# Gated scan layer followed by a tanh recurrent layer with residual sums

A Trainium2 kernel in raw Bass, and a series of changes to it. Each change is traced through the code, then its result is given.

The kernel splits 64 time steps into eight chunks of eight and keeps features on partitions, with x and most weights split into a high and a low float32r part for three-pass matmuls. The tensor queue transposes each chunk, forms two gates and a candidate in PSUM banks, and the activation, vector and gpsimd queues turn them into ratios, suffix products, prefix sums and the first layer's output x1, which is split again into x_hi and x_lo. The second layer is a recurrence: project_bias and project_product place a chunk's input products in four banks, step_part adds the recurrent product for each step, and tanh writes h_t. Even and odd chunks use different groups of four banks, and finished chunks are transposed back, all but the last through two banks of their group, and stored. All order between engines comes from explicit semaphore counts such as z_in_psum, h_ready, x1_ready and o_rows_ready.

## The inputs

The reference program's inputs, by name, type and shape:

~~~text
x: float32 [64, 64, 256]
cond_1024: float32 [64, 256]
L0_cond_W_f: float32 [256, 256]
L0_cond_b_f: float32 [256]
L0_cond_W_i: float32 [256, 256]
L0_cond_b_i: float32 [256]
L0_cond_W_h: float32 [256, 256]
L0_cond_b_h: float32 [256]
L1_cond_Wx: float32 [256, 256]
L1_cond_Wh: float32 [256, 256]
L1_cond_b: float32 [256]
~~~

## The kernel

This version passes the check below.

~~~python
from contextlib import ExitStack
import concourse.bass as bass
from concourse import mybir
F32 = mybir.dt.float32
F32R = mybir.dt.float32r
BF16 = mybir.dt.bfloat16
ALU = mybir.AluOpType
ACT = mybir.ActivationFunctionType
P = 128
B = 64
S = 64
D = 256
HALVES = D // P
T = 8
NCH = S // T
COLS = T * B
RING = 4
SUF = 3
EPS = 1e-8
WARM_UP = 9
def build(nc, x, cond, w_f, b_f, w_i, b_i, w_h, b_h, wx, wh, b_x, out):
    with ExitStack() as ctx:
        def sb(name, shape, dt=F32):
            return ctx.enter_context(nc.sbuf_tensor(name, shape, dt))
        def sem(name):
            return ctx.enter_context(nc.semaphore(name))
        x_rows = sb("x_rows", [P, 2, T // 2 * D])
        o_rows = x_rows
        d_first = x_rows[:, 0, :].rearrange("p (a c) -> p a c", a=2)
        x_hi = sb("x_hi", [P, NCH, HALVES, COLS], F32R)
        x_lo = sb("x_lo", [P, NCH, HALVES, COLS], F32R)
        r_d = sb("r_d", [P, NCH + 1, HALVES, COLS])
        q_s = sb("q_s", [P, NCH, HALVES, COLS])
        den = sb("den", [P, RING, HALVES, COLS])
        suf = sb("suf", [P, SUF, HALVES, COLS])
        h_t = sb("h_t", [P, 2, HALVES, COLS])
        w_rows = h_t[:, :, :, :].rearrange("p n a c -> p (n a c)")[:, 0:3 * HALVES * D]\
            .rearrange("p (g a d) -> p g a d", g=3, a=HALVES)
        wt_hi = sb("wt_hi", [P, 3, HALVES, D], F32R)
        wt_lo = sb("wt_lo", [P, 3, HALVES, D], F32R)
        wx_f = sb("wx_f", [P, HALVES, D])
        wx_hi = sb("wx_hi", [P, HALVES, D], F32R)
        wx_lo = sb("wx_lo", [P, HALVES, D], F32R)
        wh_f = sb("wh_f", [P, HALVES, D])
        cond_rows = sb("cond_rows", [B, D])
        bias = sb("bias", [P, 3, HALVES])
        bx_rows = sb("bx_rows", [3, D])
        bx_rest = sb("bx_rest", [3, D])
        bx_part = sb("bx_part", [3, D], BF16)
        bx_part2 = sb("bx_part2", [3, D], BF16)
        bx_3 = sb("bx_3", [3, D], BF16)
        ones = sb("ones", [3, COLS], BF16)
        ident = sb("ident", [P, P])
        eps_col = sb("eps_col", [P, 1])
        first = sb("first", [P, 1])
        ps = ctx.enter_context(nc.psum_tensor("ps", [P, 8, COLS], F32))
        XT, CAND = 4, 6
        WT, H0T, WARM = (0, 6, 7), 3, 2
        x_landed = [sem(f"x_landed{q}") for q in range(2)]
        w_landed = [sem(f"w_landed{g}") for g in range(3)]
        cond_landed = sem("cond_landed")
        wx_landed = sem("wx_landed")
        wh_landed = sem("wh_landed")
        bias_landed = sem("bias_landed")
        bx_landed = sem("bx_landed")
        zeroed = sem("zeroed")
        ident_ready = sem("ident_ready")
        wt_in_psum = sem("wt_in_psum")
        wt_hi_ready = sem("wt_hi_ready")
        wt_lo_ready = sem("wt_lo_ready")
        h0_ready = sem("h0_ready")
        bx_step = sem("bx_step")
        bx_ready = sem("bx_ready")
        xt_in_psum = sem("xt_in_psum")
        x_hi_ready = sem("x_hi_ready")
        x_lo_ready = sem("x_lo_ready")
        gate_in_psum = sem("gate_in_psum")
        gate_ready = sem("gate_ready")
        den_ready = sem("den_ready")
        ln_ready = sem("ln_ready")
        inv_ready = sem("inv_ready")
        u_ready = sem("u_ready")
        u_first_ready = sem("u_first_ready")
        r_ready = sem("r_ready")
        r_last_ready = sem("r_last_ready")
        ones_ready = sem("ones_ready")
        suf_steps = sem("suf_steps")
        i_inv_ready = sem("i_inv_ready")
        i_inv_second_ready = sem("i_inv_second_ready")
        q_ready = sem("q_ready")
        q_last_ready = sem("q_last_ready")
        cand_in_psum = sem("cand_in_psum")
        w_ready = [sem(f"w_ready{a}") for a in range(HALVES)]
        w_first_ready = sem("w_first_ready")
        w_second_ready = sem("w_second_ready")
        cand_moved = sem("cand_moved")
        w_moved_ready = sem("w_moved_ready")
        s_steps = sem("s_steps")
        d_steps = sem("d_steps")
        x_sum_ready = sem("x_sum_ready")
        xd_ready = sem("xd_ready")
        x1_ready = sem("x1_ready")
        x1_hi_ready = sem("x1_hi_ready")
        x1_lo_ready = sem("x1_lo_ready")
        z_in_psum = sem("z_in_psum")
        h_ready = sem("h_ready")
        o_ready = sem("o_ready")
        o_in_psum = sem("o_in_psum")
        o_rows_ready = sem("o_rows_ready")
        o_last_ready = sem("o_last_ready")
        o_last_in_psum = sem("o_last_in_psum")
        o_last_rows_ready = sem("o_last_rows_ready")
        o_stored = [sem(f"o_stored{q}") for q in range(2)]
        def chunk_rows(tensor, c):
            return tensor[:, c * T:(c + 1) * T, :].rearrange("b (j k) d -> j b (k d)", j=2)
        def cols(t, n=1):
            return slice(t * B, (t + n) * B)
        def half_cols(th):
            return cols(th * T // 2, T // 2)
        def d_of(c):
            return d_first if c == 0 else r_d[:, c + 1]
        def last_out_psum(k):
            at = k % 2 * D if k < 2 else 0
            return ps[:, 4 * (NCH % 2) + (2, 2, 3, 0)[k], at:at + D]
        def chunk_of(n):
            return NCH - 1 - n
        CAND_ORDER = [7, 6, 5, 0, 4, 3, 1, 2]
        CAND_BANK = [CAND, CAND, CAND, XT, 0, 2, CAND, 0]
        EARLY_AFTER = {2: 0, 4: 1, 6: 2}
        EARLY = len(EARLY_AFTER)
        def split_after(c):
            if c == 0:
                return {1: (0, 1), 5: (1, 0), 6: (1, 1)}
            if c == 1:
                return {4: (2, 0), 5: (2, 1)}
            if c == 2:
                return {0: (3, 0), 1: (3, 1), 6: (4, 0), 7: (4, 1)}
            return {5: (c + 2, 0), 6: (c + 2, 1)} if c + 2 < NCH else {}
        OUT_STEPS = [(), (5, 6), (2, 3), (4, 5)]
        TRANSPOSES = [[0] * 16,
                      [0] * 9 + [2] * 4 + [0] * 3,
                      [0] * 3 + [2] * 4 + [0] * 9,
                      [0] * 7 + [2] * 4 + [0] * 5]
        PIECES = [[0] * 16,
                  [0] * 13 + [9, 6, 9],
                  [0] * 7 + [3] * 6 + [2] * 3,
                  [0] + [2] * 6 + [0] * 4 + [3, 2, 3, 2, 2]]
        MOVED = {4: x_rows[:, 1, :].rearrange("p (a c) -> p a c", a=2), 3: h_t[:, 1], 2: den[:, RING - 1]}
        MOVED_ORDER = [4, 3, 2]
        USED_ORDER = [3, 2, 4]
        block = ctx.enter_context(nc.Block())
        @block.sync
        def _(sp):
            def load_x(n):
                for j in range(2):
                    sp.dma_start(x_rows[j * B:(j + 1) * B, n % 2, :], chunk_rows(x, chunk_of(n))[j])\
                        .then_inc(x_landed[n % 2], 16)
            load_x(0)
            for g, w in enumerate((w_f, w_i)):
                sp.dma_start(w_rows[:, g, :, :], w.rearrange("(a p) d -> p a d", p=P)).then_inc(w_landed[g], 16)
            load_x(1)
            sp.dma_start(w_rows[:, 2, :, :], w_h.rearrange("(a p) d -> p a d", p=P)).then_inc(w_landed[2], 16)
            sp.dma_start(cond_rows[:, :], cond).then_inc(cond_landed, 16)
            sp.dma_start(wx_f[:, :, :], wx.rearrange("(a p) d -> p a d", p=P)).then_inc(wx_landed, 16)
            sp.dma_start(wh_f[:, :, :], wh.rearrange("(a p) d -> p a d", p=P)).then_inc(wh_landed, 16)
            for n in range(2, NCH):
                sp.wait_ge(xt_in_psum, n - 1)
                load_x(n)
            for c in range(NCH - 1):
                sp.wait_ge(o_rows_ready, 2 * c + 2)
                for j in range(2):
                    sp.dma_start(chunk_rows(out, c)[j], o_rows[j * B:(j + 1) * B, c % 2, :])\
                        .then_inc(o_stored[c % 2], 16)
            sp.wait_ge(o_rows_ready, 2 * NCH - 1)
            for k, part in ((1, slice(0, 3 * D)), (2, slice(3 * D, 4 * D))):
                sp.wait_ge(o_last_rows_ready, k)
                for j in range(2):
                    sp.dma_start(chunk_rows(out, NCH - 1)[j][:, part],
                                 o_rows[j * B:(j + 1) * B, (NCH - 1) % 2, part]).then_inc(o_stored[1], 16)
            sp.wait_ge(o_stored[0], 32 * (NCH // 2))
            sp.wait_ge(o_stored[1], 32 * (NCH // 2 + 1))
        @block.gpsimd
        def _(pool):
            nc.gpsimd.memset(ident[:, :], 0.0).then_inc(zeroed, 1)
            pool.wait_ge(zeroed, 1)
            nc.gpsimd.affine_select(out=ident[:, :], in_=ident[:, :], compare_op=ALU.not_equal, fill=1.0,
                                    base=0, pattern=[[-1, P]], channel_multiplier=1).then_inc(ident_ready, 1)
            def i_by_den(n):
                pool.wait_ge(inv_ready, n + 1)
                nc.gpsimd.tensor_tensor(q_s[:, chunk_of(n)], q_s[:, chunk_of(n)], den[:, n % RING], ALU.mult)\
                    .then_inc(i_inv_ready, 1)
            def q_chunk(n):
                pool.wait_ge(i_inv_ready, n + 1)
                pool.wait_ge(suf_steps, HALVES * T * (n + 1))
                nc.gpsimd.tensor_tensor(q_s[:, chunk_of(n)], q_s[:, chunk_of(n)], suf[:, n % SUF], ALU.mult)\
                    .then_inc(q_ready, 1)
            def x_sum(c):
                pool.wait_ge(x_lo_ready, NCH)
                if c >= RING:
                    pool.wait_ge(o_ready, 2 * (c - RING) + 2)
                else:
                    if c < 2:
                        pool.wait_ge(i_inv_ready, NCH - RING + c + 1)
                    elif c == 2:
                        pool.wait_ge(i_inv_second_ready, 1)
                    else:
                        pool.wait_ge(i_inv_ready, NCH - 1)
                    if c < RING - 1:
                        pool.wait_ge(u_ready, NCH - RING + c + 1)
                    else:
                        pool.wait_ge(u_first_ready, 1)
                if c == RING - 1:
                    pool.wait_ge(w_moved_ready, USED_ORDER.index(2) + 1)
                nc.gpsimd.tensor_tensor(den[:, c % RING], x_hi[:, c].bitcast(F32), x_lo[:, c].bitcast(F32),
                                        ALU.add).then_inc(x_sum_ready, 1)
            def d_half(c, th):
                for t in range(th * T // 2, (th + 1) * T // 2):
                    if c or t:
                        pool.wait_ge(d_steps, T * c + t)
                    before = d_of(c)[:, :, cols(t - 1)] if t else d_of(c - 1)[:, :, cols(T - 1)]
                    nc.gpsimd.tensor_tensor(d_of(c)[:, :, cols(t)], d_of(c)[:, :, cols(t)], before, ALU.mult)\
                        .then_inc(d_steps, 1)
                pool.wait_ge(x_sum_ready, c + 1)
                pool.wait_ge(d_steps, T * c + (th + 1) * T // 2)
                nc.gpsimd.tensor_tensor(den[:, c % RING, :, half_cols(th)], den[:, c % RING, :, half_cols(th)],
                                        d_of(c)[:, :, half_cols(th)], ALU.add).then_inc(xd_ready, 1)
            def plus_eps(n):
                c = chunk_of(n)
                pool.wait_ge(suf_steps, HALVES * T * (n + 1))
                nc.gpsimd.tensor_scalar(r_d[:, c + 1], r_d[:, c + 1], 1.0, EPS, ALU.mult, ALU.add).then_inc(r_ready, 1)
            i_by_den(0)
            for n in range(NCH - 3):
                i_by_den(n + 1)
                q_chunk(n)
                plus_eps(n)
            x_sum(0)
            pool.wait_ge(inv_ready, NCH)
            nc.gpsimd.tensor_tensor(r_d[:, 1], r_d[:, 1], den[:, (NCH - 1) % RING], ALU.mult).then_inc(u_first_ready, 1)
            i_by_den(NCH - 1)
            pool.wait_ge(r_last_ready, 1)
            pool.wait_ge(h0_ready, 2)
            d_half(0, 0)
            d_half(0, 1)
            x_sum(1)
            pool.wait_ge(r_last_ready, 3)
            d_half(1, 0)
            d_half(1, 1)
            pool.wait_ge(r_ready, NCH - 3)
            for c in range(2, NCH):
                x_sum(c)
                d_half(c, 0)
                d_half(c, 1)
        @block.scalar
        def _(act):
            act.wait_ge(ones_ready, 1)
            nc.scalar.activation(first[:, :], first[:, :], ACT.Sigmoid)
            with nc.allow_non_contiguous_dma(reason="bias vectors of 1 KB"):
                for g, b in enumerate((b_f, b_i, b_h)):
                    act.dma_start(bias[:, g, :], b.rearrange("(a p) -> p a", p=P)).then_inc(bias_landed, 16)
            for j in range(3):
                act.dma_start(bx_rows[j:j + 1, :], b_x.rearrange("(a n) -> a n", a=1)).then_inc(bx_landed, 16)
            def split_x(n):
                act.wait_ge(xt_in_psum, n + 1)
                nc.scalar.activation(x_hi[:, chunk_of(n)], ps[:, XT:XT + 2], ACT.Copy).then_inc(x_hi_ready, 1)
            def split_w(g):
                act.wait_ge(wt_in_psum, g + 1)
                nc.scalar.activation(wt_hi[:, g], ps[:, WT[g]].rearrange("p (a h) -> p a h", a=HALVES), ACT.Copy)\
                    .then_inc(wt_hi_ready, 1)
            def sigmoids(n):
                c = chunk_of(n)
                for g in range(2):
                    for a in range(HALVES):
                        act.wait_ge(gate_in_psum, 4 * n + 2 * g + a + 1)
                        to = (r_d[:, c + 1, a], q_s[:, c, a])[g]
                        nc.scalar.activation(to, ps[:, 2 * g + a], ACT.Sigmoid, bias=bias[:, g, a:a + 1])\
                            .then_inc(gate_ready, 1)
            def inverses(n):
                nc.scalar.preload_act_table_set("natural_log_exp_and_others")
                for k in range(n, n + 2):
                    act.wait_ge(den_ready, k + 1)
                    nc.scalar.activation(den[:, k % RING], den[:, k % RING], ACT.Ln).then_inc(ln_ready, 1)
                    if k == n and n + 3 < NCH:
                        split_x(n + 3)
                for k in range(n, n + 2):
                    act.wait_ge(ln_ready, k + 1)
                    nc.scalar.activation(den[:, k % RING], den[:, k % RING], ACT.Exp, scale=-1.0)\
                        .then_inc(inv_ready, 1)
            split_w(0)
            split_x(0)
            split_w(1)
            split_w(2)
            act.wait_ge(wt_in_psum, 4)
            for a in range(HALVES):
                nc.scalar.activation(r_d[:, 0, a, cols(T - 1)], ps[:, H0T, cols(a)], ACT.Copy).then_inc(h0_ready, 1)
            act.wait_ge(wx_landed, 16)
            nc.scalar.activation(wx_hi[:, :, :], wx_f[:, :, :], ACT.Copy).then_inc(wt_hi_ready, 1)
            act.wait_ge(bias_landed, 48)
            split_x(1)
            for n in range(0, NCH, 2):
                sigmoids(n)
                if n + 2 < NCH:
                    split_x(n + 2)
                sigmoids(n + 1)
                inverses(n)
            def tanh(c, t):
                if c >= 2 and t == 0:
                    act.wait_ge(o_ready, 2 * (c - 1))
                if c == 1 and t == 0:
                    act.wait_ge(w_moved_ready, USED_ORDER.index(3) + 1)
                for a in range(HALVES):
                    act.wait_ge(z_in_psum, HALVES * (T * c + t) + a + 1)
                    nc.scalar.activation(h_t[:, c % 2, a, cols(t)],
                                         ps[:, 4 * (c % 2) + 2 * a + t % 2, cols(t // 2)], ACT.Tanh)\
                        .then_inc(h_ready, 1)
            def split_x1(c, th):
                act.wait_ge(x1_ready, 2 * c + th + 1)
                nc.scalar.activation(x_hi[:, c, :, half_cols(th)], den[:, c % RING, :, half_cols(th)], ACT.Copy)\
                    .then_inc(x1_hi_ready, 1)
            def out_rows(c, part):
                act.wait_ge(o_in_psum, T // 2 * c + 2 * part + 2)
                if c == 1 and part == 0:
                    act.wait_ge(w_moved_ready, USED_ORDER.index(4) + 1)
                if c >= 2 and part == 0:
                    act.wait_ge(o_stored[c % 2], 32 * (c // 2))
                nc.scalar.activation(o_rows[:, c % 2, 2 * part * D:2 * (part + 1) * D],
                                     ps[:, 4 * (c % 2) + part], ACT.Copy).then_inc(o_rows_ready, 1)
            def move_candidate(c):
                for a in range(HALVES):
                    m = CAND_ORDER.index(c)
                    act.wait_ge(cand_in_psum, 2 * m + a + 1)
                    nc.scalar.activation(MOVED[c][:, a], ps[:, CAND_BANK[m] + a], ACT.Identity,
                                         bias=bias[:, 2, a:a + 1]).then_inc(cand_moved, 1)
            def plus_eps(c):
                if c:
                    act.wait_ge(suf_steps, HALVES * T * (NCH - c))
                else:
                    act.wait_ge(u_first_ready, 1)
                nc.scalar.activation(d_of(c), r_d[:, c + 1], ACT.Identity, bias=eps_col[:, 0:1])\
                    .then_inc(r_last_ready, 1)
            nc.scalar.preload_act_table_set("sigmoid_and_others")
            act.wait_ge(xt_in_psum, NCH)
            move_candidate(4)
            move_candidate(3)
            plus_eps(0)
            plus_eps(2)
            plus_eps(1)
            act.wait_ge(i_inv_ready, NCH - 1)
            act.wait_ge(u_first_ready, 1)
            move_candidate(2)
            split_x1(0, 0)
            for c in range(NCH):
                for t in range(T):
                    tanh(c, t)
                    if t in split_after(c):
                        split_x1(*split_after(c)[t])
                    if t in OUT_STEPS[min(c, 3)]:
                        out_rows(c - 1, OUT_STEPS[min(c, 3)].index(t))
            act.wait_ge(o_last_in_psum, 2)
            act.wait_ge(o_stored[(NCH - 1) % 2], 32 * ((NCH - 1) // 2))
            nc.scalar.activation(o_rows[:, (NCH - 1) % 2, 0:2 * D].rearrange("p (k d) -> p k d", k=2),
                                 ps[:, 4 * (NCH % 2) + 2].rearrange("p (k d) -> p k d", k=2), ACT.Copy)\
                .then_inc(o_rows_ready, 1)
        @block.vector
        def _(dve):
            def chunk_split(n):
                dve.wait_ge(x_hi_ready, n + 1)
                c = chunk_of(n)
                nc.vector.tensor_tensor(x_lo[:, c], ps[:, XT:XT + 2], x_hi[:, c].bitcast(F32), ALU.subtract)\
                    .then_inc(x_lo_ready, 1)
            def weight_split(g):
                dve.wait_ge(wt_hi_ready, g + 1)
                nc.vector.tensor_tensor(wt_lo[:, g], ps[:, WT[g]].rearrange("p (a h) -> p a h", a=HALVES),
                                        wt_hi[:, g].bitcast(F32), ALU.subtract).then_inc(wt_lo_ready, 1)
            def denominator(n):
                c = chunk_of(n)
                dve.wait_ge(gate_ready, 4 * n + 4)
                if n >= RING:
                    dve.wait_ge(i_inv_ready, n - RING + 1)
                nc.vector.scalar_tensor_tensor(den[:, n % RING], r_d[:, c + 1], EPS, q_s[:, c], ALU.add, ALU.add)\
                    .then_inc(den_ready, 1)
            def ratio(n):
                c = chunk_of(n)
                dve.wait_ge(inv_ready, n + 1)
                nc.vector.tensor_tensor(r_d[:, c + 1], r_d[:, c + 1], den[:, n % RING], ALU.mult).then_inc(u_ready, 1)
                dve.wait_ge(u_ready, n + 1)
            def suffix(n, t):
                c = chunk_of(n)
                k = T - 1 - t
                if n >= SUF and k == 0:
                    dve.wait_ge(q_ready, n - SUF + 1)
                for a in range(HALVES):
                    if n or k:
                        dve.wait_ge(suf_steps, HALVES * (T * n + k - 1) + a + 1)
                    after = suf[:, n % SUF, a, cols(t + 1)] if t < T - 1 else suf[:, (n - 1) % SUF, a, cols(0)]
                    nc.vector.scalar_tensor_tensor(suf[:, n % SUF, a, cols(t)], r_d[:, c + 1, a, cols(t)], EPS, after,
                                                   ALU.add, ALU.mult).then_inc(suf_steps, 1)
            def weighted(m, a):
                dve.wait_ge(cand_in_psum, 2 * m + a + 1)
                c = CAND_ORDER[m]
                if c >= 2:
                    dve.wait_ge(q_ready, NCH - c)
                else:
                    dve.wait_ge(q_last_ready, 3)
                ready = w_ready[a] if c >= 2 else w_second_ready
                nc.vector.scalar_tensor_tensor(q_s[:, c, a], ps[:, CAND_BANK[m] + a], bias[:, 2, a:a + 1], q_s[:, c, a],
                                               ALU.add, ALU.mult).then_inc(ready, 1)
            def weighted_first(th):
                dve.wait_ge(q_last_ready, 1 + th)
                for a in range(HALVES):
                    dve.wait_ge(cand_in_psum, 2 * CAND_ORDER.index(0) + a + 1)
                    nc.vector.scalar_tensor_tensor(q_s[:, 0, a, half_cols(th)],
                                                   ps[:, CAND_BANK[CAND_ORDER.index(0)] + a, half_cols(th)],
                                                   bias[:, 2, a:a + 1], q_s[:, 0, a, half_cols(th)],
                                                   ALU.add, ALU.mult).then_inc(w_first_ready, 1)
            def moved_product(c):
                dve.wait_ge(cand_moved, 2 * MOVED_ORDER.index(c) + 2)
                if c == 2:
                    dve.wait_ge(q_last_ready, 4)
                else:
                    dve.wait_ge(q_ready, NCH - c)
                nc.vector.tensor_tensor(q_s[:, c], q_s[:, c], MOVED[c], ALU.mult).then_inc(w_moved_ready, 1)
                dve.wait_ge(w_moved_ready, USED_ORDER.index(c) + 1)
            def i_by_den_second():
                dve.wait_ge(inv_ready, NCH - 1)
                nc.vector.tensor_tensor(q_s[:, 1], q_s[:, 1], den[:, chunk_of(1) % RING], ALU.mult)\
                    .then_inc(i_inv_second_ready, 1)
            def q_last(c, th=None):
                at = half_cols(th) if th is not None else slice(0, COLS)
                if c == 1:
                    dve.wait_ge(i_inv_second_ready, 1)
                else:
                    dve.wait_ge(i_inv_ready, NCH - 1 if c == 0 else NCH - c)
                dve.wait_ge(suf_steps, HALVES * T * NCH)
                nc.vector.tensor_tensor(q_s[:, c, :, at], q_s[:, c, :, at], suf[:, chunk_of(c) % SUF, :, at], ALU.mult)\
                    .then_inc(q_last_ready, 1)
            def prefix(c, t):
                if c == 0 and t == 0:
                    return
                for a in range(HALVES):
                    if c or t > 1:
                        dve.wait_ge(s_steps, HALVES * (T * c + t - 2) + a + 1)
                    before = q_s[:, c, a, cols(t - 1)] if t else q_s[:, c - 1, a, cols(T - 1)]
                    now = q_s[:, c, a, cols(t)]
                    nc.vector.tensor_tensor(now, now, before, ALU.add).then_inc(s_steps, 1)
            def first_layer(c, th):
                dve.wait_ge(s_steps, HALVES * (T * c + (th + 1) * T // 2 - 1))
                dve.wait_ge(xd_ready, 2 * c + th + 1)
                nc.vector.tensor_tensor(den[:, c % RING, :, half_cols(th)], den[:, c % RING, :, half_cols(th)],
                                        q_s[:, c, :, half_cols(th)], ALU.add).then_inc(x1_ready, 1)
            def x1_rest(c, th):
                dve.wait_ge(x1_hi_ready, 2 * c + th + 1)
                nc.vector.tensor_tensor(x_lo[:, c, :, half_cols(th)], den[:, c % RING, :, half_cols(th)],
                                        x_hi[:, c, :, half_cols(th)].bitcast(F32), ALU.subtract)\
                    .then_inc(x1_lo_ready, 1)
            def out_sum(c, th):
                dve.wait_ge(h_ready, HALVES * (T * c + (th + 1) * T // 2))
                if c >= 2 and th == 0:
                    dve.wait_ge(o_in_psum, T // 2 * (c - 1))
                to = suf[:, c % 2].rearrange("p a (k j b) -> p j a k b", j=2, k=T // 2)[:, th]
                x1 = den[:, c % RING, :, half_cols(th)].rearrange("p a (k b) -> p a k b", b=B)
                h = h_t[:, c % 2, :, half_cols(th)].rearrange("p a (k b) -> p a k b", b=B)
                nc.vector.tensor_tensor(to, x1, h, ALU.add).then_inc(o_ready, 1)
            def out_sum_last(k):
                c, t = NCH - 1, T // 2 + k
                dve.wait_ge(h_ready, HALVES * (T * c + t + 1))
                nc.vector.tensor_tensor(suf[:, c % 2, :, cols(2 * k + 1)], den[:, c % RING, :, cols(t)],
                                        h_t[:, c % 2, :, cols(t)], ALU.add).then_inc(o_last_ready, 1)
            nc.vector.memset(first[:, :], 0.0).then_inc(ones_ready, 1)
            nc.vector.memset(eps_col[:, :], EPS).then_inc(ones_ready, 1)
            nc.vector.memset(ones[:, :], 1.0).then_inc(ones_ready, 1)
            nc.vector.memset(suf[:, SUF - 1, :, cols(0)], 1.0).then_inc(ones_ready, 1)
            weight_split(0)
            chunk_split(0)
            weight_split(1)
            weight_split(2)
            dve.wait_ge(ones_ready, 4)
            def product(m):
                for a in range(HALVES):
                    weighted(m, a)
            def suffixes(n):
                for t in range(T - 1, -1, -1):
                    suffix(n, t)
            chunk_split(1)
            dve.wait_ge(wt_hi_ready, 4)
            nc.vector.tensor_tensor(wx_lo[:, :, :], wx_f[:, :, :], wx_hi[:, :, :].bitcast(F32), ALU.subtract)\
                .then_inc(wt_lo_ready, 1)
            steps = [0]
            def bx(ins):
                steps[0] += 1
                ins.then_inc(bx_step, 1)
                dve.wait_ge(bx_step, steps[0])
            dve.wait_ge(bx_landed, 48)
            dve.wait_ge(ident_ready, 1)
            bx(nc.vector.tensor_copy(bx_part[:, :], bx_rows[:, :]))
            bx(nc.vector.tensor_scalar(bx_3[:, :], bx_part[:, :], ident[0:3, 0:1], None, ALU.mult))
            rest = bx_rows
            for j in (1, 2):
                bx(nc.vector.tensor_tensor(bx_rest[:, :], rest[:, :], bx_part[:, :], ALU.subtract))
                bx(nc.vector.tensor_copy(bx_part[:, :], bx_rest[:, :]))
                bx(nc.vector.tensor_scalar(bx_part2[:, :], bx_part[:, :], ident[0:3, j:j + 1], None, ALU.mult))
                bx(nc.vector.tensor_tensor(bx_3[:, :], bx_3[:, :], bx_part2[:, :], ALU.add))
                rest = bx_rest
            nc.vector.tensor_copy(bx_part[:, :], bx_3[:, :]).then_inc(bx_ready, 1)
            for n in range(0, NCH, 2):
                if n:
                    ratio(n - 2)
                denominator(n)
                if n + 2 < NCH:
                    chunk_split(n + 2)
                if n:
                    suffixes(n - 2)
                if n >= 4:
                    product(n // 2 - 1)
                denominator(n + 1)
                if n + 3 < NCH:
                    chunk_split(n + 3)
                if n == 2:
                    product(0)
                if n:
                    ratio(n - 1)
                    suffixes(n - 1)
            ratio(NCH - 2)
            suffixes(NCH - 2)
            dve.wait_ge(u_first_ready, 1)
            suffixes(NCH - 1)
            for th in range(2):
                q_last(0, th)
                weighted_first(th)
                for t in range(th * T // 2, (th + 1) * T // 2):
                    if t == 1 or t == T // 2:
                        dve.wait_ge(w_first_ready, 2 * th + 2)
                    prefix(0, t)
                first_layer(0, th)
                if th == 1:
                    i_by_den_second()
                x1_rest(0, th)
            q_last(1)
            product(CAND_ORDER.index(1))
            dve.wait_ge(w_second_ready, 2)
            for t in range(T):
                prefix(1, t)
            for th in range(2):
                first_layer(1, th)
            for th in range(2):
                x1_rest(1, th)
            moved_product(3)
            q_last(2)
            moved_product(2)
            for c in range(NCH):
                if c > 1:
                    out_sum(c - 1, 1)
                if c in (1, 2):
                    for th in range(2):
                        x1_rest(c + 1, th)
                if c + 2 < NCH:
                    for t in range(T):
                        prefix(c + 2, t)
                    for th in range(2):
                        first_layer(c + 2, th)
                out_sum(c, 0)
                if c == 0:
                    out_sum(0, 1)
                    moved_product(4)
                if c >= 2 and c + 2 < NCH:
                    for th in range(2):
                        x1_rest(c + 2, th)
            for k in range(T // 2):
                out_sum_last(k)
            dve.wait_ge(o_stored[(NCH - 1) % 2], 32 * ((NCH - 1) // 2))
            for k in (2, 3):
                dve.wait_ge(o_last_in_psum, k + 1)
                nc.vector.tensor_copy(o_rows[:, (NCH - 1) % 2, k * D:(k + 1) * D], last_out_psum(k))\
                    .then_inc(o_last_rows_ready, 1)
        @block.tensor
        def _(pe):
            def transpose_w(g):
                pe.wait_ge(w_landed[g], 16)
                for dk in range(HALVES):
                    for a in range(HALVES):
                        last = nc.tensor.transpose(ps[:, WT[g], dk * D + a * P:dk * D + (a + 1) * P],
                                                   w_rows[:, g, a, dk * P:(dk + 1) * P], ident[:, :])
                last.then_inc(wt_in_psum, 1)
            def transpose_x(n):
                pe.wait_ge(x_landed[n % 2], 32 * (n // 2 + 1))
                if n:
                    pe.wait_ge(x_lo_ready, n)
                for k in range(T // 2):
                    for dk in range(HALVES):
                        to = ps[:, XT + dk].rearrange("p (j k b) -> p k j b", j=2, k=T // 2)[:, k]
                        last = nc.tensor.transpose(to, x_rows[:, n % 2, k * D + dk * P:k * D + (dk + 1) * P],
                                                   ident[:, :])
                last.then_inc(xt_in_psum, 1)
            def split_products(to, w_hi, w_lo, c, dk, a, at, start=False, stop=False):
                rows = slice(a * P, (a + 1) * P)
                for n, (w, v) in enumerate(((w_lo, x_hi), (w_hi, x_lo), (w_hi, x_hi))):
                    last = nc.tensor.matmul(to, w[:, dk, rows], at(v[:, c, dk]), start=start and n == 0,
                                            stop=stop and n == 2, skip_group_check=True)
                return last
            def all_cols(v):
                return v
            def gates(n):
                pe.wait_ge(x_hi_ready, n + 1)
                pe.wait_ge(x_lo_ready, n + 1)
                for g in range(2):
                    if n == 0:
                        pe.wait_ge(wt_lo_ready, g + 1)
                    if n == 0 and g == 1:
                        pe.wait_ge(h0_ready, 2)
                    for a in range(HALVES):
                        if n:
                            pe.wait_ge(gate_ready, 4 * (n - 1) + 2 * g + a + 1)
                        for dk in range(HALVES):
                            last = split_products(ps[:, 2 * g + a], wt_hi[:, g], wt_lo[:, g], chunk_of(n), dk, a,
                                                  all_cols, dk == 0, dk == 1)
                        last.then_inc(gate_in_psum, 1)
            def candidate(m):
                if m == 0:
                    pe.wait_ge(wt_lo_ready, 3)
                if m > EARLY:
                    pe.wait_ge(gate_ready, 4 * NCH)
                before = max((k for k in range(m) if CAND_BANK[k] == CAND_BANK[m]), default=None)
                for a in range(HALVES):
                    if before is not None:
                        if CAND_ORDER[before] in MOVED:
                            pe.wait_ge(cand_moved, 2 * MOVED_ORDER.index(CAND_ORDER[before]) + a + 1)
                        else:
                            pe.wait_ge(w_ready[a], before + 1)
                    for dk in range(HALVES):
                        last = split_products(ps[:, CAND_BANK[m] + a], wt_hi[:, 2], wt_lo[:, 2], CAND_ORDER[m], dk, a,
                                              all_cols, dk == 0, dk == 1)
                    last.then_inc(cand_in_psum, 1)
            pe.wait_ge(ident_ready, 1)
            for _ in range(WARM_UP):
                nc.tensor.matmul(ps[:, WARM, 0:P], ident[:, :], ident[:, :], start=True, stop=True,
                                 skip_group_check=True)
            transpose_w(0)
            transpose_x(0)
            transpose_w(1)
            transpose_w(2)
            pe.wait_ge(cond_landed, 16)
            for a in range(HALVES):
                last = nc.tensor.transpose(ps[:, H0T, cols(a)], cond_rows[:, a * P:(a + 1) * P], ident[0:B, 0:B])
            last.then_inc(wt_in_psum, 1)
            for n in range(NCH):
                if n + 1 < NCH:
                    transpose_x(n + 1)
                gates(n)
                if n in EARLY_AFTER:
                    candidate(EARLY_AFTER[n])
            for m in range(EARLY, NCH):
                candidate(m)
            def project_bias(c, bank, n, first=True):
                a = bank // 2
                nc.tensor.matmul(ps[:, 4 * (c % 2) + bank, n], bx_part[:, a * P:(a + 1) * P], ones[:, 0:n.stop - n.start],
                                 start=first, stop=False, skip_group_check=True)
            def project_product(c, bank, part, pair, steps):
                a, par = bank // 2, bank % 2
                w, v = ((wx_lo, x_hi), (wx_hi, x_hi), (wx_hi, x_lo))[pair]
                moving = v[:, c, part].rearrange("p (s r b) -> p r s b", r=2, b=B)[:, par, steps]
                nc.tensor.matmul(ps[:, 4 * (c % 2) + bank, steps.start * B:steps.stop * B],
                                 w[:, part, a * P:(a + 1) * P], moving, start=False, stop=False, skip_group_check=True)
            def project(c, i):
                bank, part, pair = (2, 3, 0, 1)[i // 6], i // 3 % 2, i % 3
                if i % 6 == 0:
                    project_bias(c, bank, cols(0, T // 2))
                project_product(c, bank, part, pair, slice(0, T // 2))
            def project_bank(c, bank, pairs, steps, first=True):
                if 0 in pairs:
                    project_bias(c, bank, slice(steps.start * B, steps.stop * B), first)
                for part in range(HALVES):
                    for pair in pairs:
                        project_product(c, bank, part, pair, steps)
            def step_part(c, t, dk, a):
                if c or t:
                    before = h_t[:, (c - (t == 0)) % 2, dk, cols((t - 1) % T)]
                else:
                    before = r_d[:, 0, dk, cols(T - 1)]
                return nc.tensor.matmul(ps[:, 4 * (c % 2) + 2 * a + t % 2, cols(t // 2)],
                                        wh_f[:, dk, a * P:(a + 1) * P], before, start=False, stop=dk == 1,
                                        skip_group_check=True)
            def transpose_out(c, i):
                k, a = i // HALVES, i % HALVES
                if i == 0:
                    pe.wait_ge(o_ready, 2 * c + 2)
                at = k % 2 * D + a * P
                last = nc.tensor.transpose(ps[:, 4 * (c % 2) + k // 2, at:at + P],
                                           suf[:, c % 2, a, k * P:(k + 1) * P], ident[:, :])
                if a == HALVES - 1:
                    last.then_inc(o_in_psum, 1)
            def keep_warm(bank, count, n, at=0, start=True):
                for _ in range(count):
                    nc.tensor.matmul(ps[:, bank, at:at + n], wt_hi[:, 0, 0, 0:P], x_hi[:, NCH - 1, 0, 0:n],
                                     start=start, stop=True, skip_group_check=True)
            def transpose_last(k):
                if k == 0:
                    pe.wait_ge(o_ready, 2 * (NCH - 1) + 1)
                    pe.wait_ge(o_rows_ready, 2 * (NCH - 1))
                pe.wait_ge(o_last_ready, k + 1)
                for a in range(HALVES):
                    last = nc.tensor.transpose(last_out_psum(k)[:, a * P:(a + 1) * P],
                                               suf[:, (NCH - 1) % 2, a, k * P:(k + 1) * P], ident[:, :])
                last.then_inc(o_last_in_psum, 1)
            def between(c, slot):
                if c == 0:
                    if slot in (3, 11, 13):
                        keep_warm(1 - slot // 2 % 2, 2, P, at=D, start=False)
                    if slot in (0, 1):
                        project_bank(0, 1 + 2 * slot, (0, 1, 2), first_half)
                    for bank in {5: (1,), 7: (0, 2), 9: (3,)}.get(slot, ()):
                        pe.wait_ge(x1_lo_ready, 2)
                        project_bank(0, bank, (0, 1, 2), second_half, False)
                    if slot == 15:
                        pe.wait_ge(w_first_ready, 4)
                        pe.wait_ge(w_second_ready, 2)
                        pe.wait_ge(x1_hi_ready, 4)
                        for bank in (0, 2):
                            project_bank(1, bank, (0, 1), slice(0, T // 2))
                        pe.wait_ge(x1_lo_ready, 4)
                        for bank in (0, 2):
                            project_bank(1, bank, (2,), slice(0, T // 2))
                if c == 1 and slot in (0, 1):
                    project_bank(1, 1 + 2 * slot, (0, 1, 2), slice(0, T // 2))
                kind = min(c, 3)
                transposes, pieces = TRANSPOSES[kind], PIECES[kind] if c + 1 < NCH else [0] * 2 * T
                idle = not transposes[slot] and not pieces[slot] and slot % 2 and slot < 2 * T - 2
                if c > 1 and idle or c == 1 and idle and slot > 1:
                    keep_warm(4 * ((c + 1) % 2) + 3, 2, P)
                if c == NCH - 1 and slot in (14, 15):
                    transpose_last(slot - 14)
                done = sum(transposes[:slot])
                for i in range(done, done + transposes[slot]):
                    transpose_out(c - 1, i)
                done = sum(pieces[:slot])
                for i in range(done, done + pieces[slot]):
                    if i == 0:
                        pe.wait_ge(x1_lo_ready, 2 * (c + 1) + 2)
                    if i in (12, 18):
                        pe.wait_ge(o_rows_ready, 2 * (c - 1) + i // 6 - 1)
                    project(c + 1, i)
            pe.wait_ge(cand_moved, 4)
            for done, count in ((suf_steps, HALVES * T * NCH), (w_first_ready, 2), (x1_ready, 1)):
                pe.wait_ge(done, count)
                keep_warm(2, 3, COLS)
            pe.wait_ge(cand_moved, 2 * len(MOVED))
            pe.wait_ge(wt_lo_ready, 4)
            pe.wait_ge(bx_ready, 1)
            pe.wait_ge(wh_landed, 16)
            first_half, second_half = slice(0, T // 4), slice(T // 4, T // 2)
            pe.wait_ge(x1_hi_ready, 1)
            for bank in (0, 2):
                project_bank(0, bank, (0, 1), first_half)
            pe.wait_ge(x1_lo_ready, 1)
            for bank in (0, 2):
                project_bank(0, bank, (2,), first_half)
            for c in range(NCH):
                for t in range(T):
                    if c or t:
                        pe.wait_ge(h_ready, HALVES * (T * c + t) - 1)
                    step_part(c, t, 0, 0)
                    step_part(c, t, 0, 1)
                    between(c, 2 * t)
                    if c or t:
                        pe.wait_ge(h_ready, HALVES * (T * c + t))
                    step_part(c, t, 1, 0).then_inc(z_in_psum, 1)
                    step_part(c, t, 1, 1).then_inc(z_in_psum, 1)
                    between(c, 2 * t + 1)
            transpose_last(2)
            transpose_last(3)
_INS = ['x', 'cond_1024', 'L0_cond_W_f', 'L0_cond_b_f', 'L0_cond_W_i', 'L0_cond_b_i', 'L0_cond_W_h', 'L0_cond_b_h',
        'L1_cond_Wx', 'L1_cond_Wh', 'L1_cond_b']
def kernel(**inputs):
    import numpy as np
    import concourse.bacc as bacc
    from concourse.bass_utils import run_bass_kernel_spmd
    nc = bacc.Bacc("TRN2", target_bir_lowering=False, num_devices=1)
    arrays, args = {}, []
    for name in _INS:
        a = np.ascontiguousarray(inputs[name])
        arrays[f"in_{name}"] = a
        args.append(nc.dram_tensor(f"in_{name}", a.shape, mybir.dt.from_np(a.dtype), kind="ExternalInput").ap())
    out = nc.dram_tensor("out_x", (B, S, D), F32, kind="ExternalOutput").ap()
    build(nc, *args, out)
    result = run_bass_kernel_spmd(nc, [arrays], core_ids=[0])
    return result.results[0]["out_x"]
~~~

## The check

Each version is built for the chip and then run in the instruction-level simulator with its race detector on. The run must end, and the outputs must be finite and agree with the reference within bounds. A version can fail by a data race (a PSUM bank conflict among them), a semaphore race, a deadlock, NaN or inf, wrong values, a read of memory that it has not written, or a refusal by the build. The simulator fills memory that was never written with NaN and refuses most reads of bytes that still belong to an earlier tile.

## Change 1, to the kernel above

~~~diff
--- before.py
+++ after.py
@@ -702,8 +702,6 @@
                 last.then_inc(o_last_in_psum, 1)
             def between(c, slot):
                 if c == 0:
-                    if slot in (3, 11, 13):
-                        keep_warm(1 - slot // 2 % 2, 2, P, at=D, start=False)
                     if slot in (0, 1):
                         project_bank(0, 1 + 2 * slot, (0, 1, 2), first_half)
                     for bank in {5: (1,), 7: (0, 2), 9: (3,)}.get(slot, ()):
@@ -722,9 +720,6 @@
                     project_bank(1, 1 + 2 * slot, (0, 1, 2), slice(0, T // 2))
                 kind = min(c, 3)
                 transposes, pieces = TRANSPOSES[kind], PIECES[kind] if c + 1 < NCH else [0] * 2 * T
-                idle = not transposes[slot] and not pieces[slot] and slot % 2 and slot < 2 * T - 2
-                if c > 1 and idle or c == 1 and idle and slot > 1:
-                    keep_warm(4 * ((c + 1) % 2) + 3, 2, P)
                 if c == NCH - 1 and slot in (14, 15):
                     transpose_last(slot - 14)
                 done = sum(transposes[:slot])
~~~

The change removes the keep_warm matmuls issued inside between, both those in chunk 0 and those in idle slots of later chunks. Two things are to be checked: whether every semaphore count awaited by another engine is still reached without these matmuls, and whether every ps column read by tanh or out_rows gets its data and written-bits from project_bias, project_product, step_part or transpose_out alone.

keep_warm ends in `start=start, stop=True, skip_group_check=True)` with no `then_inc`, so no count includes its matmuls. `z_in_psum` rises by two in each of 64 steps, 128 in all, and the last tanh waits for 2 * 63 + 2 = 128. `o_in_psum` rises four times per chunk over seven chunks, and out_rows(6, 1) waits for 4 * 6 + 2 + 2 = 28. These counts are reached as they were.

tanh reads `cols(t // 2)`, columns 0 to 255 of a bank. In chunk 0 project_bank opens columns 0 to 127 with start=True, which clears the bits of the whole bank; the second half, with first=False, finds clear bits in columns 128 to 255 and overwrites there. Chunk 1 opens its four banks over 256 columns through project_bank, and from chunk 2 on project opens each bank with project_bias and adds six products. step_part adds to the same columns. out_rows reads 512 columns of each of two banks, and transpose_out fills each with four transposes of 128 columns. No column that is read depended on the removed matmuls.

Verdict: it passes the check.

Result: the version passed the check.

## Change 2, on top of change 1

~~~diff
--- before.py
+++ after.py
@@ -733,9 +733,13 @@
                         pe.wait_ge(o_rows_ready, 2 * (c - 1) + i // 6 - 1)
                     project(c + 1, i)
             pe.wait_ge(cand_moved, 4)
-            for done, count in ((suf_steps, HALVES * T * NCH), (w_first_ready, 2), (x1_ready, 1)):
+            for k in range(T * (NCH - 2) + 1, T * NCH + 1):
+                pe.wait_ge(suf_steps, HALVES * k)
+                keep_warm(2, 2, COLS)
+            for done, count in ((q_last_ready, 1), (w_first_ready, 2), (s_steps, 2), (s_steps, 4), (x1_ready, 1),
+                                (x1_hi_ready, 1)):
                 pe.wait_ge(done, count)
-                keep_warm(2, 3, COLS)
+                keep_warm(2, 2, COLS)
             pe.wait_ge(cand_moved, 2 * len(MOVED))
             pe.wait_ge(wt_lo_ready, 4)
             pe.wait_ge(bx_ready, 1)
@@ -750,6 +754,7 @@
             for c in range(NCH):
                 for t in range(T):
                     if c or t:
+                        keep_warm(4 * (c % 2) + 2 + t % 2, 1, D, at=D, start=False)
                         pe.wait_ge(h_ready, HALVES * (T * c + t) - 1)
                     step_part(c, t, 0, 0)
                     step_part(c, t, 0, 1)
~~~

The change replaces three keep_warm bursts before the recurrence with many shorter ones behind finer waits, and adds one keep_warm matmul before each step's h_ready wait. Two things are to be checked: whether bank 2 of ps holds no unread candidate during the bursts before the recurrence, and whether every keep_warm read of x_hi[:, NCH - 1] is ordered against the writes of split_x1.

`CAND_BANK` puts m = 5, candidate 3, into banks 2 and 3, where move_candidate(3) reads it. `MOVED_ORDER = [4, 3, 2]` with two increments each makes `pe.wait_ge(cand_moved, 4)` cover that read, and the line stands before all 22 bursts. Bank 2 is free for them.

The call per step reads columns 0 to 255 of `x_hi[:, NCH - 1, 0, 0:n]`. `split_after(5)` maps t = 5 to (7, 0), so split_x1(7, 0) follows tanh(5, 5) and rewrites those columns. tanh(5, 5) waited for `z_in_psum` 2 * 45 + 2 = 92, given by step_part(5, 5, 1, 1); matmuls complete in program order (the Trainium skill, TensorE: Matmul & The Clock Gate), so earlier reads are covered. `x1_ready` 15 comes from first_layer(7, 0), queued behind out_sum(4, 1), which waits only for chunk 4.

The keep_warm of step (5, 6) comes after that step_part, ahead of its `h_ready` wait, and increments nothing. Its read can overlap the write. Its product is never read, so a chip's output would be unharmed, but the accesses race.

Verdict: it fails with a data race.

Result: the version failed with a data race.

~~~text
RaceCondition: Single-core race (core 0)
WRITE(x_hi) without proper synchronization with prior op READ(x_hi) which is PE instruction #903, but this WRITE is only synchronized with PE instructions through #898.
Prior Instruction I-2785 :  PE Matmult out=[dt.float32@ps_set+3328:[[4096, 128], [1, 256]]] in=[dt.float32r@x_hi_set+7168:[[8192, 128], [1, 256]], dt.float32r@wt_hi_set:[[1536, 128], [1, 128]]] start_tensor_calc=False stop_tensor_calc=True tile_size=(128, 128) tile_position=(0, 0) 
Current Instruction I-766 : ACT Activation wait:S[x1_ready]>=15 out=[dt.float32r@x_hi_set+7168:[[8192, 128], [512, 2], [1, 256]]] in=[dt.float32@den_set+3072:[[4096, 128], [512, 2], [1, 256]], 0, 1, 0] func=ActivationFunctionType.Copy  update:S[x1_hi_ready]++1
~~~

## Change 3, on top of change 1

~~~diff
--- before.py
+++ after.py
@@ -733,9 +733,13 @@
                         pe.wait_ge(o_rows_ready, 2 * (c - 1) + i // 6 - 1)
                     project(c + 1, i)
             pe.wait_ge(cand_moved, 4)
-            for done, count in ((suf_steps, HALVES * T * NCH), (w_first_ready, 2), (x1_ready, 1)):
+            for k in range(T * (NCH - 2) + 1, T * NCH + 1):
+                pe.wait_ge(suf_steps, HALVES * k)
+                keep_warm(2, 2, COLS)
+            for done, count in ((q_last_ready, 1), (w_first_ready, 2), (s_steps, 2), (s_steps, 4), (x1_ready, 1),
+                                (x1_hi_ready, 1)):
                 pe.wait_ge(done, count)
-                keep_warm(2, 3, COLS)
+                keep_warm(2, 2, COLS)
             pe.wait_ge(cand_moved, 2 * len(MOVED))
             pe.wait_ge(wt_lo_ready, 4)
             pe.wait_ge(bx_ready, 1)
@@ -750,6 +754,7 @@
             for c in range(NCH):
                 for t in range(T):
                     if c or t:
+                        keep_warm(4 * (c % 2) + 2 + (t + 1) % 2, 1, D, at=D, start=False)
                         pe.wait_ge(h_ready, HALVES * (T * c + t) - 1)
                     step_part(c, t, 0, 0)
                     step_part(c, t, 0, 1)
~~~

The change splits the keep_warm bursts before the recurrence into shorter ones behind finer waits, and adds one keep_warm matmul before each step's first h_ready wait, into the bank chosen by (t + 1) % 2. Two things are to be checked: whether that matmul's bank is free of a tanh read of the preceding step, and whether its reads of x_hi[:, NCH - 1] are ordered against split_x1.

Before step (c, t) the call writes bank `4 * (c % 2) + 2 + (t + 1) % 2` from column 256. tanh of step t - 1 reads, for a = 1, bank 4 * (c % 2) + 2 + (t - 1) % 2, and the two parities are equal. Take c = 0, t = 1: both are bank 2.

step_part(0, 0, 1, 1) raises `z_in_psum` to 2, which releases tanh(0, 0) to read columns 0 to 63 of bank 2. Meanwhile the tensor queue issues seven matmuls of project_bank into bank 3, then the keep_warm into bank 2, and only afterwards waits on `h_ready`. No count orders that write behind the read. Disjoint columns do not help: the Trainium skill, PSUM — Partial Sum Buffer, forbids two engines on one bank and quadrant at once, and a colliding read can return wrong data.

The reads of `x_hi[:, NCH - 1, 0, 0:n]` hold a second fault: at step (5, 6) nothing orders them against split_x1(7, 0), which follows tanh(5, 5) and its wait for `z_in_psum` 92. That is 45 steps later, so the bank conflict is met first.

Verdict: it fails with a data race.

Result: the version failed with a data race.

~~~text
PsumBankConflict: PSUM bank conflict (core 0): Activation READ(ps) and the earlier PE WRITE(ps) both use PSUM bank 2, partitions 0-31, and nothing orders them: the earlier instruction is PE instruction #452 and engine Activation is only synchronized with PE instructions through #444. Two engines may not access one 2048-byte PSUM bank within the same 32-partition quadrant at the same time, reads included and whether or not their bytes overlap (here partitions 0-127 on PE and 0-127 on Activation): the bank is one single-ported RAM per partition and the hardware does not arbitrate. On trn2 the NEFF runs to completion and NRT reports TRAINIUM_NC_ERROR_TYPE_PSUM_COLLISION (NRT_EXEC_COMPLETED_WITH_ERR, code 1004), a colliding read can return corrupted data and a colliding Activation or DVE write is mostly dropped; measured for every pairing of a PE write, an Activation read or write and a DVE read or write in one block, clean across quadrants and across banks. Order the two with a semaphore wait, or put them on different banks. (neuron-cc's scheduler fences such pairs, in a pass concourse does not run; Tile serializes the accesses to each PSUM bank.)
[cut]
~~~

## Change 4, to the kernel above

~~~diff
--- before.py
+++ after.py
@@ -675,9 +675,10 @@
                     before = h_t[:, (c - (t == 0)) % 2, dk, cols((t - 1) % T)]
                 else:
                     before = r_d[:, 0, dk, cols(T - 1)]
-                return nc.tensor.matmul(ps[:, 4 * (c % 2) + 2 * a + t % 2, cols(t // 2)],
-                                        wh_f[:, dk, a * P:(a + 1) * P], before, start=False, stop=dk == 1,
-                                        skip_group_check=True)
+                bank = ps[:, 4 * (c % 2) + 2 * a + t % 2].rearrange("p (e n) -> p e n", e=2)
+                twice = before.unsqueeze(1).broadcast_to([P, 2, B])
+                return nc.tensor.matmul(bank[:, :, cols(t // 2)], wh_f[:, dk, a * P:(a + 1) * P], twice,
+                                        start=False, stop=dk == 1, skip_group_check=True)
             def transpose_out(c, i):
                 k, a = i // HALVES, i % HALVES
                 if i == 0:
@@ -738,9 +739,13 @@
                         pe.wait_ge(o_rows_ready, 2 * (c - 1) + i // 6 - 1)
                     project(c + 1, i)
             pe.wait_ge(cand_moved, 4)
-            for done, count in ((suf_steps, HALVES * T * NCH), (w_first_ready, 2), (x1_ready, 1)):
+            for k in range(T * (NCH - 2) + 1, T * NCH + 1):
+                pe.wait_ge(suf_steps, HALVES * k)
+                keep_warm(2, 2, COLS)
+            for done, count in ((q_last_ready, 1), (w_first_ready, 2), (s_steps, 2), (s_steps, 4), (x1_ready, 1),
+                                (x1_hi_ready, 1)):
                 pe.wait_ge(done, count)
-                keep_warm(2, 3, COLS)
+                keep_warm(2, 2, COLS)
             pe.wait_ge(cand_moved, 2 * len(MOVED))
             pe.wait_ge(wt_lo_ready, 4)
             pe.wait_ge(bx_ready, 1)
~~~

The change makes step_part write its product twice, into both column halves of its ps bank, and issues shorter, more frequent keep_warm bursts before the recurrence. Two things are to be checked: whether the second copy lands only in columns that no tanh, out_rows or accumulation still needs, and whether the bursts overwrite bank 2 only after move_candidate has read it.

`bank[:, :, cols(t // 2)]` covers 64 columns at 64 * (t // 2) and 64 more at 256 + 64 * (t // 2). tanh reads the first set, and project_bias and project_product stop at column 256, so the copy meets neither. In the recurrence, besides candidates 0 and 1 in banks 4 to 7, whose reads slot 15 of chunk 0 awaits through `w_first_ready` 4 and `w_second_ready` 2, upper columns matter only to out_rows, in the first two banks of a group, and to the last chunk's transposes. transpose_out(c - 1) runs during chunk c, after every step_part of chunk c - 1, and matmuls complete in program order; it already overwrites step_part's sums in columns 0 to 255, and overwrites the copies alike. The next step_part in those two banks belongs to chunk c + 1, behind project pieces 12 and 18, which wait for `o_rows_ready` 2c - 1 and 2c: both out_rows(c - 1) copies. The last chunk steps in banks 4 to 7 while transpose_last uses banks 2, 3 and 0.

Candidate 3 is m = 5, in banks 2 and 3. move_candidate(4) and move_candidate(3) give two increments each, so `pe.wait_ge(cand_moved, 4)` follows both reads, and it precedes the loop over k. Afterwards project_bank opens bank 2 with start=True. The finer waits can be met: the work behind `suf_steps`, `q_last_ready`, `w_first_ready`, `s_steps`, `x1_ready` and `x1_hi_ready` needs from the tensor queue only transposes, gates and candidates, which all precede the loop. Both places hold.

Verdict: it passes the check.

Result: the version passed the check.

## Change 5, on top of change 4

This one passes the check and is taken as given; some later changes start from it.

~~~diff
--- before.py
+++ after.py
@@ -675,10 +675,9 @@
                     before = h_t[:, (c - (t == 0)) % 2, dk, cols((t - 1) % T)]
                 else:
                     before = r_d[:, 0, dk, cols(T - 1)]
-                bank = ps[:, 4 * (c % 2) + 2 * a + t % 2].rearrange("p (e n) -> p e n", e=2)
-                twice = before.unsqueeze(1).broadcast_to([P, 2, B])
-                return nc.tensor.matmul(bank[:, :, cols(t // 2)], wh_f[:, dk, a * P:(a + 1) * P], twice,
-                                        start=False, stop=dk == 1, skip_group_check=True)
+                return nc.tensor.matmul(ps[:, 4 * (c % 2) + 2 * a + t % 2, cols(t // 2)],
+                                        wh_f[:, dk, a * P:(a + 1) * P], before, start=False, stop=dk == 1,
+                                        skip_group_check=True)
             def transpose_out(c, i):
                 k, a = i // HALVES, i % HALVES
                 if i == 0:
~~~

## Change 6, on top of change 5

~~~diff
--- before.py
+++ after.py
@@ -689,7 +689,8 @@
                     last.then_inc(o_in_psum, 1)
             def keep_warm(bank, count, n, at=0, start=True):
                 for _ in range(count):
-                    nc.tensor.matmul(ps[:, bank, at:at + n], wt_hi[:, 0, 0, 0:P], x_hi[:, NCH - 1, 0, 0:n],
+                    nc.tensor.matmul(ps[:, bank, at:at + n], wt_hi[:, 0, 0, 0:P],
+                                     wt_hi[:, 1].rearrange("p a d -> p (a d)")[:, 0:n],
                                      start=start, stop=True, skip_group_check=True)
             def transpose_last(k):
                 if k == 0:
@@ -722,9 +723,6 @@
                     project_bank(1, 1 + 2 * slot, (0, 1, 2), slice(0, T // 2))
                 kind = min(c, 3)
                 transposes, pieces = TRANSPOSES[kind], PIECES[kind] if c + 1 < NCH else [0] * 2 * T
-                idle = not transposes[slot] and not pieces[slot] and slot % 2 and slot < 2 * T - 2
-                if c > 1 and idle or c == 1 and idle and slot > 1:
-                    keep_warm(4 * ((c + 1) % 2) + 3, 2, P)
                 if c == NCH - 1 and slot in (14, 15):
                     transpose_last(slot - 14)
                 done = sum(transposes[:slot])
@@ -759,6 +757,7 @@
             for c in range(NCH):
                 for t in range(T):
                     if c or t:
+                        keep_warm(4 * (c % 2) + 2 + t % 2, 1, D, at=D, start=False)
                         pe.wait_ge(h_ready, HALVES * (T * c + t) - 1)
                     step_part(c, t, 0, 0)
                     step_part(c, t, 0, 1)
~~~

The change makes keep_warm stream wt_hi[:, 1] instead of x_hi, drops its idle-slot calls, and adds one call before each recurrence step's first h_ready wait. Two things are to be checked: whether wt_hi[:, 1] is fully written before every keep_warm and unchanged afterwards, and whether the added start=False matmul leaves the sums and written-bits of its bank's lower columns intact with no concurrent reader.

`wt_hi[:, 1]` is written by split_w(1) alone. weight_split(1) waits for `wt_hi_ready` 2 and raises `wt_lo_ready` to 2, and gates(0) contains `pe.wait_ge(wt_lo_ready, g + 1)` with g = 1. Every keep_warm follows that wait on the tensor queue, and the view has HALVES * D = 512 columns, the largest n. The activation queue's later splits write `wt_hi[:, 2]`, `wx_hi` and `x_hi`, so the operand stays fixed.

The added matmul writes columns 256 to 511 with start=False. By the Trainium skill, PSUM — Partial Sum Buffer, it clears no bits and sets only those of its own columns, so sums in columns 0 to 255 stay, and chunk 0's second half still finds clear bits in columns 128 to 255.

At step t the bank is 4 * (c % 2) + 2 + t % 2. From t = 2 on its previous tanh reader, step t - 2, is covered by step t - 1's wait for `h_ready` 2 * (8c + t - 1); for t below 2 the previous reader is a tanh of chunk c - 2, counted by the waits of chunk c - 1, or in chunks 0 and 1 a candidate read, covered by `cand_moved` 4 or `w_second_ready` 2. tanh(c, t - 1) reads the other parity, at t = 0 tanh(c - 1, 7) reads the other group, and out_rows reads the first two banks of the other group. No reader shares the bank.

Verdict: it passes the check.

Result: the version passed the check.

## Change 7, on top of change 5

~~~diff
--- before.py
+++ after.py
@@ -759,6 +759,7 @@
             for c in range(NCH):
                 for t in range(T):
                     if c or t:
+                        keep_warm(4 * (c % 2) + 2 + t % 2, 1, D, at=D, start=False)
                         pe.wait_ge(h_ready, HALVES * (T * c + t) - 1)
                     step_part(c, t, 0, 0)
                     step_part(c, t, 0, 1)
~~~

The change adds one keep_warm matmul before each recurrence step's first h_ready wait, writing the upper columns of bank 4 * (c % 2) + 2 + t % 2, while the idle-slot calls stay. Two things are to be checked: whether the earlier tanh read of that bank has finished by then, and whether each keep_warm read of x_hi[:, NCH - 1] is ordered against split_x1's writes.

At step (c, t) the call writes bank `4 * (c % 2) + 2 + t % 2`. The last tanh there in the chunk is step t - 2 with a = 1, and the second wait of step t - 1, `h_ready` 2 * (8c + t - 1), counts it. tanh(c, t - 1) uses banks of the other parity, so the bank is free.

The operand is `x_hi[:, NCH - 1, 0, 0:n]`, columns 0 to 255 of chunk 7. The kept idle-slot calls run in chunks 1, 2 and 7, since `PIECES[3]` and `TRANSPOSES[3]` fill every odd slot of chunks 3 to 6. The added call runs in chunk 5 too. There the activation queue issues split_x1(7, 0) after tanh(5, 5), having waited for `z_in_psum` 92 from step_part(5, 5, 1, 1), and for `x1_ready` 15, which rests on chunk 4 through out_sum(4, 1).

The keep_warm of step (5, 6) is issued after that step_part and before the next `h_ready` wait. Read and rewrite of the same columns are unordered, a race. The product goes to unread columns, so a chip's output would be unharmed.

Verdict: it fails with a data race.

Result: the version failed with a data race.

~~~text
RaceCondition: Single-core race (core 0)
WRITE(x_hi) without proper synchronization with prior op READ(x_hi) which is PE instruction #917, but this WRITE is only synchronized with PE instructions through #912.
Prior Instruction I-2799 :  PE Matmult out=[dt.float32@ps_set+3328:[[4096, 128], [1, 256]]] in=[dt.float32r@x_hi_set+7168:[[8192, 128], [1, 256]], dt.float32r@wt_hi_set:[[1536, 128], [1, 128]]] start_tensor_calc=False stop_tensor_calc=True tile_size=(128, 128) tile_position=(0, 0) 
Current Instruction I-766 : ACT Activation wait:S[x1_ready]>=15 out=[dt.float32r@x_hi_set+7168:[[8192, 128], [512, 2], [1, 256]]] in=[dt.float32@den_set+3072:[[4096, 128], [512, 2], [1, 256]], 0, 1, 0] func=ActivationFunctionType.Copy  update:S[x1_hi_ready]++1
~~~

## Change 8, to the kernel above

~~~diff
--- before.py
+++ after.py
@@ -755,6 +755,7 @@
             for c in range(NCH):
                 for t in range(T):
                     if c or t:
+                        keep_warm(4 * (c % 2) + 2 + (t + 1) % 2, 1, D, at=D, start=False)
                         pe.wait_ge(h_ready, HALVES * (T * c + t) - 1)
                     step_part(c, t, 0, 0)
                     step_part(c, t, 0, 1)
~~~

The change adds, before each recurrence step's first h_ready wait, one keep_warm matmul into the upper columns of bank 4 * (c % 2) + 2 + (t + 1) % 2. Two things are to be checked: whether its operand x_hi[:, NCH - 1, 0, 0:D] is never read while split_x1 rewrites it, and whether tanh of the preceding step is not reading that bank meanwhile.

The call reads columns 0 to 255 of `x_hi[:, NCH - 1, 0, 0:n]`. split_x1(7, 0) rewrites them after tanh(5, 5), knowing the tensor queue up to `z_in_psum` 92, step_part(5, 5, 1, 1). The keep_warm of step (5, 6) comes after that matmul and before its `h_ready` wait, so the two are unordered. This is a fault, but it lies in chunk 5.

The bank is `4 * (c % 2) + 2 + (t + 1) % 2`. At c = 0, t = 1 that is bank 2. step_part(0, 0, 1, 0) and step_part(0, 0, 1, 1) bring `z_in_psum` to 2, and tanh(0, 0) with a = 1 then reads columns 0 to 63 of bank 2. `between(c, 2 * t + 1)` with t = 0 issues project_bank into bank 3, and the keep_warm into columns 256 to 511 of bank 2 follows with no wait between it and that step.

The wait on `h_ready` stands after the call, so the matmul can write bank 2 during the tanh read, in all four quadrants. The columns differ, but the bank is one RAM per partition and the hardware does not arbitrate. Step (0, 1) precedes step (5, 6), so this collision is met first.

Verdict: it fails with a data race.

Result: the version failed with a data race.

~~~text
PsumBankConflict: PSUM bank conflict (core 0): Activation READ(ps) and the earlier PE WRITE(ps) both use PSUM bank 2, partitions 0-31, and nothing orders them: the earlier instruction is PE instruction #417 and engine Activation is only synchronized with PE instructions through #409. Two engines may not access one 2048-byte PSUM bank within the same 32-partition quadrant at the same time, reads included and whether or not their bytes overlap (here partitions 0-127 on PE and 0-127 on Activation): the bank is one single-ported RAM per partition and the hardware does not arbitrate. On trn2 the NEFF runs to completion and NRT reports TRAINIUM_NC_ERROR_TYPE_PSUM_COLLISION (NRT_EXEC_COMPLETED_WITH_ERR, code 1004), a colliding read can return corrupted data and a colliding Activation or DVE write is mostly dropped; measured for every pairing of a PE write, an Activation read or write and a DVE read or write in one block, clean across quadrants and across banks. Order the two with a semaphore wait, or put them on different banks. (neuron-cc's scheduler fences such pairs, in a pass concourse does not run; Tile serializes the accesses to each PSUM bank.)
[cut]
~~~
